# A change to a kernel

A Trainium2 kernel in raw Bass. Each change is traced through the code before it is run; then its result is given, and at the end why.

## The inputs

From the reference program:

~~~python
kernel_name = 'mk_adaln_ffn_d4_seqx_r4_04f6e2'
~~~

The reference program's inputs, by name, type and shape:

~~~text
x: float32 [2, 1024, 256]
itok_B_0_8: int32 [2]
itok_B_0_2: int32 [2]
itok_B_0_30: int32 [2]
itok_B_0_15: int32 [2]
L0_cond_W1: float32 [10, 256, 64]
L0_cond_b1: float32 [10, 64]
L0_cond_W2: float32 [10, 64, 256]
L0_cond_b2: float32 [10, 256]
L0_cond_gamma: float32 [10, 256]
L0_cond_beta: float32 [10, 256]
L0_ffn_Wr: float32 [256, 8]
L0_ffn_br: float32 [8]
L0_ffn_W1: float32 [8, 256, 1024]
L0_ffn_b1: float32 [8, 1024]
L0_ffn_W2: float32 [8, 1024, 256]
L0_ffn_b2: float32 [8, 256]
L1_cond_W1: float32 [256, 64]
L1_cond_b1: float32 [64]
L1_cond_v: float32 [64]
L1_ffn_W1: float32 [8, 256, 1024]
L1_ffn_b1: float32 [8, 1024]
L1_ffn_W2: float32 [8, 1024, 256]
L1_ffn_b2: float32 [8, 256]
L1_ffn_Wr: float32 [256, 8]
L1_ffn_br: float32 [8]
L2_cond_W: float32 [32, 256, 256]
L2_cond_b: float32 [32, 256]
L2_ffn_w_red: float32 [256, 16]
L2_ffn_wg: float32 [8, 16]
L2_ffn_W1: float32 [8, 256, 512]
L2_ffn_b1: float32 [8, 512]
L2_ffn_W2: float32 [8, 512, 256]
L2_ffn_b2: float32 [8, 256]
L3_cond_weight: float32 [16, 256, 256]
L3_cond_bias: float32 [16, 256]
L3_ffn_router_weight: float32 [32, 256]
L3_ffn_e_score_bias: float32 [32]
L3_ffn_gate_up_proj: float32 [32, 256, 256]
L3_ffn_down_proj: float32 [32, 256, 128]
L3_ffn_shared_gate_w: float32 [256, 256]
L3_ffn_shared_up_w: float32 [256, 256]
L3_ffn_shared_down_w: float32 [256, 256]
~~~

## The kernel

This version passes the check below. Parts that the changes do not touch are left out, as marked.

~~~python
import concourse.bass as bass
from concourse import mybir
from contextlib import ExitStack
F32 = mybir.dt.float32
F32R = mybir.dt.float32r
I32 = mybir.dt.int32
ALU = mybir.AluOpType
ACT = mybir.ActivationFunctionType
AX = mybir.AxisListType
P = 128
B, SEQ, D = 2, 1024, 256
NT = B * SEQ // P
TPB = SEQ // P
CH = 512
NC = B * SEQ // CH
TPC = CH // P
# ... lines 17 to 26 left out
E3 = 32
E3S = 34
SPARSE = (1, 2)
BT = 256
BTT = BT // P
BLOCKS = B * SEQ // BT + 8
STEPS = BLOCKS // 2
SCOLS = BLOCKS * BTT
PW = D + 2
NCAR = 2 * TPB
def build(nc, t):
    with ExitStack() as ctx:
        def sb(name, shape, dt=F32):
            return ctx.enter_context(nc.sbuf_tensor(name, shape, dt))
        def sem(name):
            return ctx.enter_context(nc.semaphore(name))
        X = sb("x_tok", [P, NT, D])
# ... lines 44 to 55 left out
        W1l = sb("w1_lo", [P, 2, KD * SUB], F32R)
# ... lines 57 to 61 left out
        SC = sb("scratch", [P, 8, CH])
        G = sb("gates", [P, NT, E3S + 1])
        IO = sb("iota_f32", [P, 64])
        RS16 = sb("reset16", [P, 8 * NT])
        SLOTf = sb("slot_f32", [P, NT])
        SLOT = sb("slot", [P, NT], I32)
        SLO = sb("slot_low", [P, NT], I32)
        SHI = sb("slot_high", [P, NT], I32)
        LANE = sb("lane", [P, P], I32)
# ... lines 71 to 75 left out
        B2B = sb("b2_block", [P, 2, D])
        BLK = [sb(f"blocks{L}", [1, 64], I32) for L in SPARSE]
# ... lines 78 to 81 left out
        ZW = [[x[:, 0:NT * D // 2], x[:, NT * D // 2:]] for x in (Zf, SCf)]
        WB1h, WB1l = (x[:, 0:NT * D].rearrange("p (b n) -> p b n", b=2) for x in (TBh, TBl))
        WB2h, WB2l = (x[:].rearrange("p k n -> p (k n)").rearrange("p (b n) -> p b n", b=2) for x in (TAh, TAl))
        OHL = TBh[:, 0:NT * P].rearrange("p (t j) -> p t j", j=P)
# ... lines 86 to 102 left out
        RW = [GR if L == 2 else 8 if L < 2 else E3 for L in range(4)]
# ... lines 104 to 110 left out
        SM = sb("small", [P, 8, NT])
# ... lines 112 to 124 left out
        RS = SC[:, 7, :]
# ... lines 126 to 196 left out
        s_gate = sem("gates")
# ... lines 198 to 222 left out
        s_used3 = sem("counts3_read")
        s_cnt3p = sem("counts3_ps")
        s_list3 = sem("list3")
        s_zd = sem("z_rows_stored")
# ... lines 227 to 233 stand in the diff
        s_add = sem("added")
        s_w1raw = [[sem(f"w1_raw{L}_{k}") for k in range(2)] for L in SPARSE]
        s_w1hi = [sem(f"w1_hi{L}") for L in SPARSE]
        s_w1sp = [sem(f"w1_split{L}") for L in SPARSE]
        s_w2raw = [[sem(f"w2_raw{L}_{k}") for k in range(2)] for L in SPARSE]
        s_w2hi = [sem(f"w2_hi{L}") for L in SPARSE]
        s_w2sp = [sem(f"w2_split{L}") for L in SPARSE]
        s_bb = [sem(f"b1_block{L}") for L in SPARSE]
        s_xb = [[sem(f"x_block{L}_{k}") for k in range(2)] for L in SPARSE]
# ... lines 243 to 246 left out
        s_yst = [[sem(f"y_stored{L}_{k}") for k in range(2)] for L in SPARSE]
# ... lines 248 to 257 left out
        def _(sp):
            sp.dma_start(IDS[0:1, 0:8], t["ids"]).then_inc(s_ids, 16)
            for c in range(NC):
                sp.dma_start(X[:, c * TPC:(c + 1) * TPC, :],
# ... lines 262 to 264 left out
            lang = [sp.value_load(IDS[0:1, b:b + 1], min_val=0, max_val=9) for b in range(B)]
            for b in range(B):
                sp.dma_start(W1r[:, b * KD * A0:(b + 1) * KD * A0].rearrange("p (k a) -> p k a", k=KD),
                             t["L0_cond_W1"][bass.ds(lang[b], 1), :, :].rearrange("o (k p) a -> p (o k) a", p=P)
                             ).then_inc(s_craw, 16)
                sp.dma_start(W1r[0:A0, 256 + b * D:256 + (b + 1) * D],
                             t["L0_cond_W2"][bass.ds(lang[b], 1), :, :].rearrange("o a d -> a (o d)")
                             ).then_inc(s_craw, 16)
            for b in range(B):
                sp.dma_start(CB0[:, b:b + 1], t["L0_cond_b1"][bass.ds(lang[b], 1), :].rearrange("o a -> a o")
                             ).then_inc(s_cb0, 16)
            for b in range(B):
                for n, name in enumerate(("L0_cond_b2", "L0_cond_gamma", "L0_cond_beta")):
                    sp.dma_start(HF[:, n, b * D:(b + 1) * D],
                                 t[name][bass.ds(lang[b], 1), :].broadcast_to([P, D])).then_inc(s_rows, 16)
            for L, name in enumerate(("L0_ffn_Wr", "L1_ffn_Wr", "L2_ffn_w_red", "L3_router_t")):
                sp.dma_start(Rr[L][:], t[name].rearrange("(k p) e -> p k e", p=P)).then_inc(s_small, 16)
            sp.dma_start(BR[0][:], t["L0_ffn_br"].unsqueeze(0).broadcast_to([P, 8])).then_inc(s_small, 16)
            sp.dma_start(BR[1][:], t["L1_ffn_br"].unsqueeze(0).broadcast_to([P, 8])).then_inc(s_small, 16)
            sp.dma_start(BR[3][:], t["L3_ffn_e_score_bias"].unsqueeze(0).broadcast_to([P, E3])).then_inc(s_small, 16)
# ... lines 285 to 287 left out
            sp.dma_start(CB1[:], t["L1_cond_b1"].unsqueeze(1)).then_inc(s_small, 16)
            sp.dma_start(V1[:], t["L1_cond_v"].unsqueeze(1)).then_inc(s_small, 16)
            sp.dma_start(WG[:, 0:GR], t["L2_ffn_wg"]).then_inc(s_small, 16)
            cat = [sp.value_load(IDS[0:1, 4 + b:5 + b], min_val=0, max_val=31) for b in range(B)]
            emb = [sp.value_load(IDS[0:1, 6 + b:7 + b], min_val=0, max_val=15) for b in range(B)]
            for b in range(B):
                sp.dma_start(CB3[:, b, :], t["L3_cond_b"][:, bass.ds(emb[b], 1), :].rearrange("p o k -> p (o k)")
                             ).then_inc(s_small, 16)
            def sub_weights(L, s):
                if L < 3:
                    sp.dma_start(W1r[:], t[f"L{L}_w1"][bass.ds(s, 1)].rearrange("o p f -> p (o f)")).then_inc(s_wraw[L], 16)
                    sp.dma_start(W2r[:], t[f"L{L}_w2"][bass.ds(s, 1)].rearrange("o p f -> p (o f)")).then_inc(s_wraw[L], 16)
                else:
                    sp.dma_start(W1r[:, 0:KD * D], t["L3_w1"][bass.ds(s, 1)].rearrange("o p f -> p (o f)")
                                 ).then_inc(s_wraw[L], 16)
                    sp.dma_start(W2r[:, 0:D], t["L3_w2"][bass.ds(s, 1)].rearrange("o p f -> p (o f)")
                                 ).then_inc(s_wraw[L], 16)
# ... lines 305 to 321 stand in the diff
                for c in range(NC):
                    sp.wait_ge(done, TPC * (c + 1))
                    sp.dma_start(ZD.rearrange("(t p) d -> p t d", p=P)[:, c * TPC:(c + 1) * TPC, :],
                                 Z[:, c * TPC:(c + 1) * TPC, :]).then_inc(s_zd, 16)
# ... lines 326 to 337 stand in the diff
                    sp.dma_start(W1r[:, b * KD * D:(b + 1) * KD * D].rearrange("p (k d) -> p k d", k=KD),
                                 t["L2_cond_W" if L == 0 else "L3_cond_weight"][bass.ds(row[b], 1), :, :]
                                 .rearrange("o (k p) d -> p (o k) d", p=P)).then_inc(s_craw, 16)
                for k in range(2):
                    sp.wait_ge(s_yst[L][k], steps * (16 * BTT))
# ... lines 343 to 346 left out
                if L == 0:
                    for b in range(B):
                        sp.dma_start(W2r[:, b * D:(b + 1) * D], t["L2_cond_b"][bass.ds(cat[b], 1), :]
                                     .broadcast_to([P, D])).then_inc(s_row, 16)
            for L in range(4):
                sp.wait_ge(s_csplit, L + 1)
                if L == 3:
                    sub_weights(3, E3)
                    sp.wait_ge(s_wsplit[3], 1)
                    sub_weights(3, E3 + 1)
                    sp.wait_ge(s_list3, 1)
                    steps = sp.value_load(L3G[0:1, 63:64], min_val=1, max_val=STEPS3)
                    with sp.Fori(2, E3S) as s:
                        with sp.If(s < steps * 2):
                            e = sp.value_load(L3W[0:1, bass.ds(s, 1)], min_val=0, max_val=E3S - 1)
# ... lines 362 to 375 left out
            for c in range(NC):
                sp.wait_ge(s_yfree[3], steps * (TPC * UPI) + max(0, YC - TPC * (NC - c - 1)))
                sp.dma_start(t["out"].rearrange("b (t p) d -> p (b t) d", p=P)[:, c * TPC:(c + 1) * TPC, :],
                             X[:, c * TPC:(c + 1) * TPC, :]).then_inc(s_out, 16)
            sp.wait_ge(s_out, 16 * NC)
        @block.gpsimd
        def _(gp):
            gp.dma_start(MODEi[:], t["L1_mode"].unsqueeze(0).broadcast_to([P, B])).then_inc(s_mode, 16)
# ... lines 384 to 387 left out
            gp.iota(LANE[:], [[1, P]], base=0, channel_multiplier=0).then_inc(s_const, 1)
# ... lines 389 to 414 left out
            gp.iota(SLOT[:], [[P, NT]], base=1, channel_multiplier=1).then_inc(s_const1, 1)
            gp.iota(TOKG[:], [[P, SCOLS]], base=B * SEQ + 1, channel_multiplier=1).then_inc(s_const1, 1)
            gp.wait_ge(s_rows, 16 * 3 * B)
            for n in range(NT):
                if n % TPC == 0:
                    gp.wait_ge(s_x[n // TPC], 16)
                gp.tensor_tensor(Z[:, n, :], X[:, n, :], HF[:, 0, n // TPB * D:(n // TPB + 1) * D], ALU.add).then_inc(s_xb2, 1)
# ... lines 422 to 427 left out
            def gather(L, i, k):
                q = i * 2 + k
                if i:
                    gp.wait_ge(s_xps[L], q - 1)
                for tt in range(BTT):
                    gp.indirect_dma_start(XB[:, k, tt, :], None, ZD,
                                          bass.IndirectOffsetOnAxis(ap=TOKG[:, q * BTT + tt:q * BTT + tt + 1], axis=0)
                                          ).then_inc(s_xb[L][k], 16)
# ... lines 436 to 445 stand in the diff
                    gp.wait_ge(s_yev[L], BTT * (q + 1) + tt + 1)
                    gp.indirect_dma_start(YD, bass.IndirectOffsetOnAxis(ap=TOKS[:, q * BTT + tt:q * BTT + tt + 1], axis=0),
                                          YB[:, k, tt, :], None).then_inc(s_yst[L][k], 16)
            for L in range(2):
                gp.wait_ge(s_tok, L + 1)
                gp.wait_ge(s_zd, 16 * NC * (L + 1))
                for k in range(2):
                    gather(L, 0, k)
                gp.wait_ge(s_list, L + 1)
                steps = gp.value_load(BLK[L][0:1, 63:64], min_val=1, max_val=STEPS)
# ... lines 456 to 477 stand in the diff
                nc.tensor.matmul(out, lh, rh, start=first, stop=False)
                nc.tensor.matmul(out, lh, rl, start=False, stop=False)
                return nc.tensor.matmul(out, ll, rh, start=False, stop=last)
            def transposes(n, src, ready, then=None):
                for c in range(NC):
# ... lines 483 to 491 left out
                    if then and c:
                        then(c - 1)
                if then:
                    then(NC - 1)
# ... lines 496 to 505 left out
            def logits(L):
                E = RW[L]
                for c in range(NC):
                    pe.wait_ge(s_lts, LT0[L] + c + 1)
                    for j in range(TPC):
                        n = c * TPC + j
                        last = nc.tensor.transpose(PS[:, 4, n * E:(n + 1) * E], LT[0:E, c, j * P:(j + 1) * P],
                                                   ident[0:E, 0:E])
                last.then_inc(s_lg, 1)
            def bias():
                pe.wait_ge(s_gate, 1)
                for n in range(NT):
                    last = nc.tensor.transpose(PS[0:8, 4 + n // TPC, (n % TPC) * P:(n % TPC + 1) * P],
                                               G[:, n, 0:8], ident[:])
                last.then_inc(s_gt, 1)
                pe.wait_ge(s_gts, 1)
                for n in range(NT):
                    if n >= 4:
                        pe.wait_ge(s_bu, n - 3)
                    nc.tensor.matmul(PS[:, 4 + n % 4, 0:D], SC[0:8, 4 + n // TPC, (n % TPC) * P:(n % TPC + 1) * P],
                                     B2[:], start=True, stop=True).then_inc(s_by, 1)
                pe.wait_ge(s_bu, NT)
            def ffn(L, gates):
                fh, fl = FEAT[L]
                def hidden(q, u):
                    s, c = (u // NC) % 2, u % NC
                    for f in range(FB):
                        if f == 0 and c == 0:
                            pe.wait_ge(s_wsplit[L], (q + NC) // NC if isinstance(q, int) else q[0] * 2 + u // NC + 1)
                        if not (isinstance(q, int) and q == 0):
                            pe.wait_ge(s_hhi[L], FB * (q[0] * UPI + u - 1) + f + 1)
                        for k in range(KD):
                            w = slice(k * SUB + f * P, k * SUB + (f + 1) * P)
# ... lines 539 to 542 left out
                def output(i, u):
                    s, c = u // NC, u % NC
                    pe.wait_ge(s_hlo[L], FB * (i * UPI + u + 1))
                    for j in range(TPC):
                        pe.wait_ge(s_yfree[L], TPC * (i * UPI + u) + j + 1)
                        for f in range(FB):
                            tok = slice(j * P, (j + 1) * P)
                            w = slice(f * D, (f + 1) * D)
# ... lines 551 to 565 left out
                step(steps - 1, True)
            def ranks(L):
                pe.wait_ge(s_oh, L + 1)
                nc.tensor.matmul(PS[:, 5, 0:8 * NT], TM[:, 0, :], SC[:, 3, 0:8 * NT], start=True, stop=True)
# ... lines 570 to 577 stand in the diff
            def blocks(L):
                NF = LAYERS[SPARSE[L]][1] // P
                def trans(i, k):
                    first = isinstance(i, int) and i == 0
                    pe.wait_ge(s_xb[L][k], i * (16 * BTT) + 16 * BTT)
                    if not first:
                        pe.wait_ge(s_xlo[L], i * 2 + k - 1)
                    for m in range(KD):
                        for tt in range(BTT):
# ... lines 587 to 589 left out
                def hidden(i, k, first=False):
                    q = i * 2 + k
                    pe.wait_ge(s_xlo[L], q + 1)
                    pe.wait_ge(s_w1sp[L], q + 1)
                    for f in range(NF):
                        if not first or f >= 4:
                            pe.wait_ge(s_hhi[SPARSE[L]], NF * q + f - 3)
                        out = PS[:, f % 4, (f // 4) * BT:(f // 4 + 1) * BT]
                        for m in range(KD):
                            w = slice((m * NF + f) * P, (m * NF + f + 1) * P)
                            last = mm3(out, WB1h[:, k, w], WB1l[:, k, w], XTh[:, k, m, :], XTl[:, k, m, :],
                                       m == 0, m == KD - 1)
                        last.then_inc(s_hps[SPARSE[L]], 1)
                def output(i, k):
                    q = i * 2 + k
                    pe.wait_ge(s_w2sp[L], q + 1)
                    pe.wait_ge(s_hlo[SPARSE[L]], NF // 2 * (q + 1))
                    for j in range(BTT):
                        pe.wait_ge(s_yev[L], BTT * q + j + 1)
                        for f in range(NF):
                            tok = slice((f % 2) * BT + j * P, (f % 2) * BT + (j + 1) * P)
                            w = slice(f * D, (f + 1) * D)
# ... lines 612 to 631 left out
            def ffn3():
                fh, fl = FEAT[3]
                def hidden(i, u, first=False):
                    s, c = (u // NC) % 2, u % NC
                    if c == 0:
                        pe.wait_ge(s_wsplit[3], 1 if first else i * 2 + u // NC + 1)
# ... lines 638 to 681 left out
            transposes("x0", X, lambda c: pe.wait_ge(s_x[c], 16))
# ... lines 683 to 826 left out
        def _(act):
# ... lines 828 to 845 left out
            def ffn(L, gates):
                func = LAYERS[L][2]
                BL = B1[L]
                def unit(i, u, first=False):
                    s, c = (u // NC), u % NC
                    for f in range(FB):
                        if first:
# ... lines 853 to 859 left out
                        act.activation(HF[:, f, :], PS[:, f, :], func, bias=b1)
                        act.activation(HTh[:, u % 2, f, :], PS[:, f, :], func, bias=b1).then_inc(s_hhi[L], 1)
                def step(i, final):
                    n = (2 if final else 3) * FB
                    act.wait_ge(s_hhi[L], FB * (i * UPI + 1))
                    act.activation(BS[:, 0:n], BL[:, bass.ds(i * 2 * FB, n)], ACT.Copy).then_inc(s_b1[L], 1)
# ... lines 866 to 874 left out
            def blocks(L):
                func = LAYERS[SPARSE[L]][2]
                NF = LAYERS[SPARSE[L]][1] // P
                N1 = KD * NF * P
                act.wait_ge(s_list, L + 1)
                steps = act.value_load(BLK[L][0:1, 63:64], min_val=1, max_val=STEPS)
                def weights(i, k):
                    q = i * 2 + k
                    slot = BLK[L][0:1, q:q + 1] if isinstance(q, int) else BLK[L][0:1, bass.ds(q, 1)]
                    e = act.value_load(slot, min_val=0, max_val=7)
                    if not isinstance(q, int):
# ... lines 886 to 891 stand in the diff
                    act.activation(WB1h[:, k, 0:N1], ZW[k][0][:, 0:N1], ACT.Copy).then_inc(s_w1hi[L], 1)
                def xt(i, k):
                    q = i * 2 + k
                    act.wait_ge(s_xps[L], q + 1)
                    if not isinstance(q, int):
                        act.wait_ge(s_hps[SPARSE[L]], NF * (q - 1))
                    act.activation(XTh[:, k].rearrange("p k n -> p (k n)"), PS[:, 6 + k, :], ACT.Copy).then_inc(s_xhi[L], 1)
                def hidden(i, k, first=False):
                    q = i * 2 + k
                    act.wait_ge(s_bb[L], q + 1)
                    for f in range(NF):
                        act.wait_ge(s_hps[SPARSE[L]], NF * q + f + 1)
                        if not first:
                            act.wait_ge(s_hlo[SPARSE[L]], NF // 2 * (q - 1) + f // 2 + 1)
                            act.wait_ge(s_yev[L], BTT * q)
                        b1 = BB[:, k, f:f + 1]
                        part = slice((f % 2) * BT, (f % 2 + 1) * BT)
                        ps = PS[:, f % 4, (f // 4) * BT:(f // 4 + 1) * BT]
                        act.activation(HF[:, f // 2, part], ps, func, bias=b1)
                        act.activation(HTh[:, k, f // 2, part], ps, func,
                                       bias=b1).then_inc(s_hhi[SPARSE[L]], 1)
# ... lines 913 to 918 left out
                with act.Fori(0, STEPS) as i:
                    with act.If(i + 1 < steps):
                        weights(i + 1, 0)
                    with act.If(i < steps):
                        hidden(i, 1)
                    with act.If(i + 1 < steps):
# ... lines 925 to 945 left out
            for c in range(NC):
# ... lines 947 to 953 left out
                act.activation(HTh[0:A0, c % 2, 0, :], PS[0:A0, 4 + c % 2, :], ACT.Relu,
                               bias=CB0[:, b:b + 1]).then_inc(s_chi, 1)
                if c >= 2:
                    act.wait_ge(s_var, c - 1)
                    half = slice((c - 2) * TPB, (c - 1) * TPB)
                    act.activation(SM[:, 0, half], SM[:, 0, half], ACT.Sqrt).then_inc(s_std, 1)
# ... lines 960 to 963 left out
            for c in range(NC):
                act.wait_ge(s_ch, CH0[1] + c + 1)
                act.activation(HF[0:A0, c, :], PS[0:A0, 4 + c % 2, :], ACT.Tanh, bias=CB1[:, 0:1]).then_inc(s_chf, 1)
# ... lines 967 to 979 left out
            def pooled(b, h):
                act.wait_ge(s_den, 2 * b + h + 1)
                for j in range(TPC):
                    n = b * TPB + h * TPC + j
                    act.activation(Z[:, n, :], PS[:, h * TPC + j, 0:D], ACT.Copy, scale=SM[:, 2, n:n + 1]).then_inc(s_z1, 1)
# ... lines 985 to 1000 left out
            def linear_cond(L):
                transposes(f"x{L}", TBhv)
                CB = CB3
                for g in range(KD * NC):
# ... lines 1005 to 1009 left out
                    act.activation(TAh[:, m, c * CH:(c + 1) * CH], PS[:, 4 + g % 4, :], ACT.Identity,
                                   bias=CB[:, c // 2, m:m + 1]).then_inc(s_chi, 1)
# ... lines 1012 to 1016 left out
            act.activation(SM[0:8, 4, 0:1], SM[0:8, 4, 0:1], ACT.Sqrt).then_inc(s_sq, 1)
# ... lines 1018 to 1022 left out
            exps(3, NT * E3)
            ffn3()
        @block.vector
        def _(dve):
            steps_done = [0]
            def link(ins):
                steps_done[0] += 1
                ins.then_inc(s_dve, 1)
                dve.wait_ge(s_dve, steps_done[0])
            def lo(out, full, hi):
                return nc.vector.tensor_tensor(out, full, hi.bitcast(F32), ALU.subtract)
            def transposes(n, dh, dl, chunk=None):
                for g in range(KD * NC) if chunk is None else range(KD * chunk, KD * chunk + KD):
                    c, k = g // KD, g % KD
                    dve.wait_ge(s_thi, TR0[n] + g + 1)
                    lo(dl[:, k, c * CH:(c + 1) * CH], PS[:, g % 4, :], dh[:, k, c * CH:(c + 1) * CH]).then_inc(s_tlo, 1)
            def cond_split(L, parts):
                dve.wait_ge(s_craw, CRAW[L])
                for rows, cols in parts:
                    link(nc.vector.tensor_copy(W1h[0:rows, 1, cols], W1r[0:rows, cols]))
                    last = lo(W1l[0:rows, 1, cols], W1r[0:rows, cols], W1h[0:rows, 1, cols])
                    link(last)
                dve.sem_inc(s_csplit, 1)
            def split_into(L, buf, s, after):
                n1, n2 = (KD * SUB, FB * D) if L < 3 else (KD * D, D)
                dve.wait_ge(s_wraw[L], s * 32 + 32)
                if after is not None:
                    dve.wait_ge(s_yfree[L], TPC + after)
                nc.vector.tensor_copy(W1h[:, buf, 0:n1], W1r[:, 0:n1]).then_inc(s_whi[L], 1)
                nc.vector.tensor_copy(W2h[:, buf, 0:n2], W2r[:, 0:n2]).then_inc(s_whi[L], 1)
                dve.wait_ge(s_whi[L], s * 2 + 1)
# ... lines 1054 to 1060 stand in the diff
                dve.wait_ge(s_lg, L + 1)
                if L < 2:
                    link(nc.vector.tensor_tensor(lg, ps, BR[L][:].unsqueeze(1).broadcast_to([P, NT, E]), ALU.add))
                else:
                    link(nc.vector.tensor_copy(lg, ps))
                link(nc.vector.tensor_reduce(SM[:, 5, :], lg, axis=AX.X, op=ALU.max))
                nc.vector.tensor_tensor(lg, lg, SM[:, 5, :].unsqueeze(2).broadcast_to([P, NT, E]),
                                        ALU.subtract).then_inc(s_sub, 1)
# ... lines 1069 to 1100 stand in the diff
                own, upto, even = (SC[:, 2, 256 + 8 * k:264 + 8 * k] for k in range(3))
                dve.wait_ge(s_rank, L + 1)
                link(nc.vector.tensor_copy(tot.rearrange(et, e=8),
                                           PS[:, 5, ET:2 * ET].rearrange("p (t e) -> p e t", e=8)))
                link(nc.vector.tensor_tensor_scan(cum, RS16[:], tot, 0.0, ALU.mult, ALU.add))
                count = cum.rearrange(et, e=8)[:, :, NT - 1:NT]
                link(nc.vector.tensor_scalar(even, IO[:, 0:8], float(BT), None, ALU.mult))
                link(nc.vector.tensor_tensor(cmp, count.broadcast_to([P, 8, 8]),
                                             even.unsqueeze(1).broadcast_to([P, 8, 8]), ALU.is_gt))
                link(nc.vector.tensor_reduce(own, cmp, axis=AX.X, op=ALU.add))
                link(nc.vector.tensor_tensor_scan(upto, ONE[:, 0:8], own, 0.0, ALU.mult, ALU.add))
                link(nc.vector.tensor_tensor(own, upto, own, ALU.subtract))
                link(nc.vector.tensor_tensor(off, cum, tot, ALU.subtract))
                link(nc.vector.scalar_tensor_tensor(off.rearrange(et, e=8), own.unsqueeze(2).broadcast_to([P, 8, NT]),
                                                    float(BT), off.rearrange(et, e=8), ALU.mult, ALU.add))
                link(nc.vector.tensor_tensor(tmp, PS[:, 5, 0:ET].rearrange("p (t e) -> p t e", e=8),
# ... lines 1117 to 1131 stand in the diff
                                             IO[0:1, 0:BLOCKS].unsqueeze(2).broadcast_to([1, BLOCKS, 8]), ALU.is_le))
                link(nc.vector.tensor_reduce(exp, hit, axis=AX.X, op=ALU.add))
                link(nc.vector.tensor_scalar(exp, exp, 7.0, None, ALU.min))
                link(nc.vector.tensor_copy(BLK[L][:, 0:BLOCKS], exp))
                link(nc.vector.tensor_scalar(even[0:1], IO[0:1, 0:8], 2.0, None, ALU.mult))
# ... lines 1137 to 1144 stand in the diff
                link(nc.vector.tensor_single_scalar(EMPTY[:], inv, 0.0, ALU.is_equal))
                link(nc.vector.tensor_tensor(EMPTY[:], EMPTY[:], DUMP[:], ALU.mult))
                link(nc.vector.scalar_tensor_tensor(TOKS[:], inv, -1.0, EMPTY[:], ALU.add, ALU.add))
                dve.sem_inc(s_tok, 1)
            def blocks(L):
                NF = LAYERS[SPARSE[L]][1] // P
                N1, N2 = KD * NF * P, NF * D
                dve.wait_ge(s_list, L + 1)
                steps = dve.value_load(BLK[L][0:1, 63:64], min_val=1, max_val=STEPS)
                def w1_lo(q, k):
                    dve.wait_ge(s_w1hi[L], q + 1)
                    lo(WB1l[:, k, 0:N1], ZW[k][0][:, 0:N1], WB1h[:, k, 0:N1]).then_inc(s_w1sp[L], 1)
                def w2_split(i, k):
                    q = i * 2 + k
                    dve.wait_ge(s_w2raw[L][k], i * 16 + 16)
                    nc.vector.tensor_copy(WB2h[:, k, 0:N2], ZW[k][1][:, 0:N2]).then_inc(s_w2hi[L], 1)
                    dve.wait_ge(s_w2hi[L], q + 1)
                    lo(WB2l[:, k, 0:N2], ZW[k][1][:, 0:N2], WB2h[:, k, 0:N2]).then_inc(s_w2sp[L], 1)
                def x_lo(q, k):
                    dve.wait_ge(s_xhi[L], q + 1)
                    lo(XTl[:, k].rearrange("p k n -> p (k n)"), PS[:, 6 + k, :],
                       XTh[:, k].rearrange("p k n -> p (k n)")).then_inc(s_xlo[L], 1)
                def lows(q, k):
                    for f in range(NF // 2):
                        dve.wait_ge(s_hhi[SPARSE[L]], NF * q + 2 * f + 2)
# ... lines 1170 to 1185 stand in the diff
                        w1_lo(i * 2 + 2, 0)
                    with dve.If(i < steps):
                        w2_split(i, 1)
                        lows(i * 2 + 1, 1)
                    with dve.If(i + 1 < steps):
                        x_lo(i * 2 + 2, 0)
                    with dve.If(i < steps):
                        outputs(i, 0)
                    with dve.If(i + 1 < steps):
                        w1_lo(i * 2 + 3, 1)
# ... lines 1196 to 1198 left out
                    with dve.If(i < steps):
                        outputs(i, 1)
            def add_back(L, n0, dh, dl):
                for c in range(NC + 1):
                    if c < NC:
                        dve.wait_ge(s_x[c], 16 * (L + 2))
                        for n in range(c * TPC, (c + 1) * TPC):
                            nc.vector.scalar_tensor_tensor(X[:, n, :], Z[:, n, :], SM[:, 1, n:n + 1], X[:, n, :],
# ... lines 1207 to 1209 left out
            def bias():
                for n in range(NT):
                    dve.wait_ge(s_by, n + 1)
                    nc.vector.tensor_tensor(X[:, n, :], PS[:, 4 + n % 4, 0:D], X[:, n, :], ALU.add).then_inc(s_bu, 1)
            def ffn(L, gates):
                def lows(i, u, first=False):
                    for f in range(FB):
                        dve.wait_ge(s_hhi[L], f + 1 if first else FB * (i * UPI + u) + f + 1)
                        lo(HTl[:, u % 2, f, :], HF[:, f, :], HTh[:, u % 2, f, :]).then_inc(s_hlo[L], 1)
                def gated(i, u):
                    c = u % NC
                    e = i
                    for j in range(TPC):
                        n = c * TPC + j
                        dve.wait_ge(s_y[L], TPC * (i * UPI + u) + j + 1)
                        nc.vector.scalar_tensor_tensor(X[:, n, :], PS[:, 4 + j, 0:D], G[:, n, bass.ds(e, 1)],
                                                       X[:, n, :], ALU.mult, ALU.add).then_inc(s_yfree[L], 1)
# ... lines 1227 to 1235 left out
                dve.sem_inc(s_yfree[L], TPC)
# ... lines 1237 to 1242 left out
            def ffn3():
                def mid(i, u):
# ... lines 1245 to 1249 left out
                    lo(HTl[:, u % 2, 0, :], HF[:, 2 + u % 2, :], HTh[:, u % 2, 0, :]).then_inc(s_hlo[3], 1)
                def gated(i, u, e):
                    c = u % NC
                    for j in range(TPC):
                        n = c * TPC + j
                        dve.wait_ge(s_y[3], TPC * (i * UPI + u) + j + 1)
                        nc.vector.scalar_tensor_tensor(X[:, n, :], PS[:, 4 + j, 0:D], G[:, n, bass.ds(e, 1)],
                                                       X[:, n, :], ALU.mult, ALU.add).then_inc(s_yfree[3], 1)
                split_into(3, 0, 0, None)
                dve.sem_inc(s_yfree[3], YC)
                dve.sem_inc(s_hm3, 2)
                link(nc.vector.memset(G[:, :, E3:E3S], 1.0))
                link(nc.vector.memset(G[:, :, E3S:E3S + 1], 0.0))
                lg, pr = softmax(3, E3)
                link(nc.vector.tensor_tensor(pr, pr, bc(SM[:, 7, :], E3), ALU.mult))
                link(nc.vector.tensor_tensor(lg, pr, BR[3][:].unsqueeze(1).broadcast_to([P, NT, E3]), ALU.add))
                mid(0, 0)
                for n in range(NT):
                    last = nc.vector.max(SC[:, 4, n * 8:(n + 1) * 8], lg[:, n, :])
                link(last)
                mid(0, 1)
                gated(0, 0, E3)
                split_into(3, 1, 1, YC - TPC)
                bar = SC[:, 4, 0:NT * 8].rearrange("p (t e) -> p t e", e=8)[:, :, TOP_K - 1:TOP_K].broadcast_to([P, NT, E3])
                eq = SC[:, 2, :].rearrange("p (t e) -> p t e", e=E3)
                run = SC[:, 3, :].rearrange("p (t e) -> p t e", e=E3)
                gt = SC[:, 5, :].rearrange("p (t e) -> p t e", e=E3)
# ... lines 1277 to 1283 stand in the diff
                nc.vector.tensor_reduce(SC[:, 6, 0:E3], run.rearrange("p t e -> p e t"), axis=AX.X,
                                        op=ALU.add).then_inc(s_cnt3, 1)
                dve.wait_ge(s_cnt3, 1)
                mid(0, 2)
                gated(0, 1, E3)
                link(nc.vector.tensor_tensor(run, run, pr, ALU.mult))
                link(nc.vector.tensor_reduce(SM[:, 5, :], run, axis=AX.X, op=ALU.add))
                link(nc.vector.tensor_scalar(SM[:, 6, :], SM[:, 5, :], 1e-12, None, ALU.max))
                link(nc.vector.reciprocal(SM[:, 7, :], SM[:, 6, :]))
                link(nc.vector.tensor_tensor(G[:, :, 0:E3], run, bc(SM[:, 7, :], E3), ALU.mult))
                mid(0, 3)
                gated(0, 2, E3)
                mid(0, 4)
                gated(0, 3, E3)
                used, place, val = (SC[0:1, 7, 64 * k:64 * k + E3] for k in range(3))
                wl, gl, inuse = (SC[0:1, 7, 192 + 64 * k:192 + 64 * k + E3S] for k in range(3))
                num = SC[0:1, 7, 384:385]
                hit = Z[0:1, 0:5, :].rearrange("p a c -> p (a c)")[:, 0:E3S * E3].rearrange("p (i e) -> p i e", e=E3)
                dve.wait_ge(s_cnt3p, 1)
                link(nc.vector.tensor_single_scalar(used, PS[0:1, 5, 0:E3], 0.0, ALU.is_gt))
                dve.sem_inc(s_used3, 1)
                link(nc.vector.tensor_tensor_scan(place, ONE[0:1, 0:E3], used, 0.0, ALU.mult, ALU.add))
                link(nc.vector.tensor_scalar(num, place[:, E3 - 1:E3], 2.0, None, ALU.add))
                link(nc.vector.tensor_tensor(place, place, used, ALU.subtract))
                link(nc.vector.tensor_scalar(place, place, 2.0, None, ALU.add))
                link(nc.vector.tensor_tensor(val, used, IO[0:1, 0:E3], ALU.mult))
                link(nc.vector.tensor_tensor(hit, IO[0:1, 0:E3S].unsqueeze(2).broadcast_to([1, E3S, E3]),
                                             place.unsqueeze(1).broadcast_to([1, E3S, E3]), ALU.is_equal))
                link(nc.vector.tensor_tensor(hit, hit, val.unsqueeze(1).broadcast_to([1, E3S, E3]), ALU.mult))
                link(nc.vector.tensor_reduce(wl, hit, axis=AX.X, op=ALU.add))
                link(nc.vector.tensor_scalar(wl[:, 0:2], IO[0:1, 0:2], float(E3), None, ALU.add))
                mid(0, 5)
                gated(0, 4, E3 + 1)
# ... lines 1317 to 1355 left out
            def adapter_lo(c):
                dve.wait_ge(s_chi, CHI0[0] + c + 1)
                lo(HTl[0:A0, c % 2, 0, :], HF[0:A0, 3, :], HTh[0:A0, c % 2, 0, :]).then_inc(s_clo, 1)
            def variances(b):
                bs = slice(b * TPB, (b + 1) * TPB)
                dve.wait_ge(s_aggr, (b + 1) * TPB)
                nc.vector.tensor_scalar(SM[:, 0, bs], MV[:, bs, 1], LN_EPS, None, ALU.add).then_inc(s_var, 1)
# ... lines 1363 to 1391 left out
            for L in range(4):
                link(nc.vector.tensor_copy(Rh[L][:], Rr[L][:]))
                lo(Rl[L][:], Rr[L][:], Rh[L][:]).then_inc(s_rsplit, 1)
# ... lines 1395 to 1397 left out
            lg, pr = softmax(0, 8)
# ... lines 1399 to 1415 left out
            nc.vector.tensor_tensor(G[:, :, 0:8], term, pr, ALU.mult).then_inc(s_gate, 1)
# ... lines 1417 to 1419 left out
            dve.sem_inc(s_clo, 1)
# ... lines 1421 to 1424 left out
            dve.sem_inc(s_xr, 1)
# ... lines 1426 to 1491 left out
            def args(b, h):
# ... lines 1493 to 1495 left out
                for j in range(TPC):
                    n = h * TPC + j
                    last = nc.vector.scalar_tensor_tensor(SC[:, 4 + h, j * P:(j + 1) * P], row[:, n * P:(n + 1) * P],
                                                          SM[:, 0, b * TPB + n:b * TPB + n + 1], DM[:, b, :],
                                                          ALU.subtract, ALU.max)
                last.then_inc(s_arg, 1)
            def carry_out(b):
                row = SC[0:NCAR, 2 * b:2 * b + 2, :].rearrange("p a (t j) -> p (a t) j", j=P)
                dve.wait_ge(s_sc_sb, B)
                nc.vector.scalar_tensor_tensor(E2a.rearrange("p (t j) -> p t j", j=P), row, CM[:, b, 3:4],
                                               M2[:].unsqueeze(2).broadcast_to([NCAR, TPB, P]),
                                               ALU.subtract, ALU.max).then_inc(s_e2a, 1)
            def weights_lo(b, h):
                dve.wait_ge(s_phi, 2 * b + h + 1)
                lo(HTl[:, b, h, :], HF[:, h, :], HTh[:, b, h, :]).then_inc(s_plo, 1)
            def normalize(b, h):
                dve.wait_ge(s_pmm, 2 * b + h + 1)
                bs = slice(b * TPB + h * TPC, b * TPB + (h + 1) * TPC)
                link(nc.vector.tensor_tensor(SM[:, 4, bs], PS[:, h * TPC:(h + 1) * TPC, D], SM[:, 3, bs], ALU.mult))
                nc.vector.reciprocal(SM[:, 2, bs], SM[:, 4, bs]).then_inc(s_den, 1)
            scans(0)
            for b in range(B):
# ... lines 1518 to 1521 left out
                lo(E1l[:, b], E1a[:, b], E1h[:, b]).then_inc(s_e1l, 1)
# ... lines 1523 to 1526 left out
                lo(CARl[:, b, :], PS[0:NCAR, 7, 0:PW], CARh[:, b, :]).then_inc(s_carl, 1)
                dve.wait_ge(s_e2h, b + 1)
                lo(E2l[:, b], E2a, E2h[:, b]).then_inc(s_e2l, 1)
                weights_lo(b, 1)
                if b + 1 < B:
                    scans(b + 1)
                normalize(b, 0)
# ... lines 1534 to 1540 stand in the diff
                add_back(1, f"x{L}", TBhv, TBlv)
                for g in range(KD * NC):
                    c, m = g // KD, g % KD
                    dve.wait_ge(s_chi, CHI0[L] + g + 1)
                    lo(TAl[:, m, c * CH:(c + 1) * CH], HF[:, g % 4, :], TAh[:, m, c * CH:(c + 1) * CH]).then_inc(s_clo, 1)
            link(nc.vector.tensor_tensor(WG[:, GR:2 * GR], WG[:, 0:GR], WG[:, 0:GR], ALU.mult))
            nc.vector.tensor_reduce(SM[0:8, 4, 0:1], WG[:, GR:2 * GR], axis=AX.X, op=ALU.add).then_inc(s_ss, 1)
            cond_split(2, [(P, slice(0, B * KD * D))])
# ... lines 1549 to 1555 left out
            transposes("z2", TAh, TAl)
            dve.wait_ge(s_sq, 1)
            link(nc.vector.tensor_scalar(SM[0:8, 4, 1:2], SM[0:8, 4, 0:1], 1e-4, None, ALU.max))
            link(nc.vector.reciprocal(SM[0:8, 4, 2:3], SM[0:8, 4, 1:2]))
            nc.vector.tensor_scalar(WG[:, 2 * GR:3 * GR], WG[:, 0:GR], SM[0:8, 4, 2:3], None, ALU.mult).then_inc(s_wgn, 1)
# ... lines 1561 to 1567 stand in the diff
def kernel(**inputs):
    import numpy as np
    import concourse.bacc as bacc
    from concourse.bass_utils import run_bass_kernel_spmd
    a = {k: np.asarray(v) for k, v in inputs.items()}
# ... lines 1573 to 1580 left out
    for L, (E, F, _) in enumerate(LAYERS):
        w1, w2 = a[f"L{L}_ffn_W1"], a[f"L{L}_ffn_W2"]
        if L in SPARSE:
            ins[f"L{L}_w1"] = w1.reshape(E, KD, P, F).transpose(0, 2, 1, 3).reshape(E, P, KD * F)
            ins[f"L{L}_w2"] = w2.reshape(E, F // P, P, D).transpose(0, 2, 1, 3).reshape(E, P, F // P * D)
            ins[f"L{L}_b1_t"] = a[f"L{L}_ffn_b1"].reshape(E * F // P, P).T
            continue
        ins[f"L{L}_w1"] = w1.reshape(E, KD, P, F // SUB, SUB).transpose(0, 3, 2, 1, 4).reshape(-1, P, KD * SUB)
        ins[f"L{L}_w2"] = w2.reshape(E, F // SUB, FB, P, D).transpose(0, 1, 3, 2, 4).reshape(-1, P, FB * D)
        ins[f"L{L}_b1_t"] = a[f"L{L}_ffn_b1"].reshape(E * F // P, P).T
# ... lines 1591 to 1607 left out
~~~

## The check

Each version is built for the chip and then run in the instruction-level simulator with its race detector on. The run must end, and the outputs must be finite and agree with the reference within bounds. A version can fail by a data race, a semaphore race, a deadlock, NaN or inf, wrong values, a read of memory that it has not written, or a refusal by the build. The simulator fills memory that was never written with NaN and refuses most reads of bytes that still belong to an earlier tile.

## Change 1, to the kernel above

~~~diff
--- before.py
+++ after.py
@@ -227,7 +227,8 @@
         s_inv = sem("slots_onehot")
         s_invp = sem("slot_tokens_ps")
         s_tok = sem("slot_tokens")
-        s_b2 = [sem(f"b2_block{L}") for L in SPARSE]
+        s_b2 = [[sem(f"b2_block{L}_{k}") for k in range(2)] for L in SPARSE]
+        s_yb = [sem(f"y_buffer{L}") for L in SPARSE]
         s_oh = sem("onehot")
         s_rank = sem("ranks")
         s_list = sem("block_list")
@@ -305,17 +306,18 @@
             def block_weights(L):
                 F = LAYERS[SPARSE[L]][1]
                 w1, w2 = t[f"L{SPARSE[L]}_w1"], t[f"L{SPARSE[L]}_w2"]
-                def load(i, k):
+                def expert(i, k):
                     q = i * 2 + k
-                    first = isinstance(i, int)
-                    e = sp.value_load(BLK[L][0:1, q:q + 1] if first else BLK[L][0:1, bass.ds(q, 1)],
-                                      min_val=0, max_val=7)
-                    if not first:
-                        sp.wait_ge(s_w1sp[L], q - 1)
+                    return sp.value_load(BLK[L][0:1, q:q + 1] if isinstance(q, int) else BLK[L][0:1, bass.ds(q, 1)],
+                                         min_val=0, max_val=7)
+                def load_w1(i, k, e):
+                    if not isinstance(i, int):
+                        sp.wait_ge(s_w1sp[L], i * 2 + k - 1)
                     sp.dma_start(ZW[k][0][:, 0:KD * F], w1[bass.ds(e, 1)].rearrange("o p f -> p (o f)")
                                  ).then_inc(s_w1raw[L][k], 16)
-                    if not first:
-                        sp.wait_ge(s_w2sp[L], q - 1)
+                def load_w2(i, k, e):
+                    if not isinstance(i, int):
+                        sp.wait_ge(s_w2sp[L], i * 2 + k - 1)
                     sp.dma_start(ZW[k][1][:, 0:KD * F], w2[bass.ds(e, 1)].rearrange("o p f -> p (o f)")
                                  ).then_inc(s_w2raw[L][k], 16)
                 done = s_z1 if L == 0 else s_z2
@@ -326,12 +328,19 @@
                 sp.wait_ge(s_list, L + 1)
                 steps = sp.value_load(BLK[L][0:1, 63:64], min_val=1, max_val=STEPS)
                 sp.wait_ge(s_zd, 16 * NC * (L + 1))
-                load(0, 0)
-                load(0, 1)
+                first = [expert(0, k) for k in range(2)]
+                load_w1(0, 0, first[0])
+                for k in range(2):
+                    sp.wait_ge(s_xb[L][k], 16 * BTT)
+                load_w1(0, 1, first[1])
+                for k in range(2):
+                    load_w2(0, k, first[k])
                 with sp.Fori(0, STEPS) as i:
                     with sp.If(i + 1 < steps):
                         for k in range(2):
-                            load(i + 1, k)
+                            e = expert(i + 1, k)
+                            load_w1(i + 1, k, e)
+                            load_w2(i + 1, k, e)
                 sp.wait_ge(s_xps[L], steps * 2)
                 row = cat if L == 0 else emb
                 for b in range(B):
@@ -436,10 +445,11 @@
             def bias(L, i, k):
                 q = i * 2 + k
                 e = gp.value_load(BLK[L][0:1, q:q + 1], min_val=0, max_val=7)
-                if i:
-                    gp.wait_ge(s_yst[L][k], 16 * BTT * i)
                 gp.dma_start(B2B[:, k, :], t[f"L{SPARSE[L]}_ffn_b2"][bass.ds(e, 1), :].broadcast_to([P, D])
-                             ).then_inc(s_b2[L], 16)
+                             ).then_inc(s_b2[L][k], 16)
+            def buffer_left(L, i, k):
+                gp.wait_ge(s_yst[L][k], 16 * BTT * i)
+                gp.sem_inc(s_yb[L], 1)
             def scatter(L, i, k):
                 q = i * 2 + k
                 for tt in range(BTT):
@@ -456,22 +466,29 @@
                 with gp.If(steps > 1):
                     for k in range(2):
                         gather(L, 1, k)
-                bias(L, 0, 0)
+                for k in range(2):
+                    bias(L, 0, k)
+                gp.sem_inc(s_yb[L], 2)
                 for i in range(STEPS):
                     if i + 2 < STEPS:
                         with gp.If(steps > i + 2):
                             gather(L, i + 2, 0)
                     with gp.If(steps > i):
-                        bias(L, i, 1)
+                        if i:
+                            buffer_left(L, i, 1)
                         scatter(L, i, 0)
-                    if i + 2 < STEPS:
-                        with gp.If(steps > i + 2):
-                            gather(L, i + 2, 1)
                     if i + 1 < STEPS:
                         with gp.If(steps > i + 1):
                             bias(L, i + 1, 0)
+                            if i + 2 < STEPS:
+                                with gp.If(steps > i + 2):
+                                    gather(L, i + 2, 1)
+                            buffer_left(L, i + 1, 0)
                     with gp.If(steps > i):
                         scatter(L, i, 1)
+                    if i + 1 < STEPS:
+                        with gp.If(steps > i + 1):
+                            bias(L, i + 1, 1)
         @block.tensor
         def _(pe):
             def mm3(out, lh, ll, rh, rl, first, last):
@@ -570,8 +587,9 @@
                 nc.tensor.matmul(PS[:, 5, 8 * NT:16 * NT], ONE[:], SC[:, 3, 0:8 * NT],
                                  start=True, stop=True).then_inc(s_rank, 1)
             def slot_tokens(L):
-                pe.wait_ge(s_inv, L + 1)
                 for n in range(NT):
+                    if n % TPC == 0:
+                        pe.wait_ge(s_inv, (1 + NC) * L + n // TPC + 2)
                     last = nc.tensor.matmul(PS[:, 5, 16 * NT:16 * NT + SCOLS], OHL[:, n, :], OHH[:, n, :],
                                             start=n == 0, stop=n == NT - 1)
                 last.then_inc(s_invp, 1)
@@ -886,6 +904,8 @@
                         act.wait_ge(s_hhi[SPARSE[L]], NF * (q - 1))
                         act.wait_ge(s_bb[L], q)
                     act.activation(BB[:, k, 0:NF], B1[SPARSE[L]][:, bass.ds(e * NF, NF)], ACT.Copy).then_inc(s_bb[L], 1)
+                    if isinstance(q, int) and q == 1:
+                        return
                     if not isinstance(q, int):
                         act.wait_ge(s_hps[SPARSE[L]], NF * (q - 1))
                     act.wait_ge(s_w1raw[L][k], i * 16 + 16)
@@ -1054,7 +1074,7 @@
                 lo(W1l[:, buf, 0:n1], W1r[:, 0:n1], W1h[:, buf, 0:n1])
                 dve.wait_ge(s_whi[L], s * 2 + 2)
                 lo(W2l[:, buf, 0:n2], W2r[:, 0:n2], W2h[:, buf, 0:n2]).then_inc(s_wsplit[L], 1)
-            def softmax(L, E, meanwhile=None):
+            def softmax(L, E, meanwhile=None, then=None):
                 lg = SC[:, 0, 0:NT * E].rearrange("p (t e) -> p t e", e=E)
                 pr = SC[:, 1, 0:NT * E].rearrange("p (t e) -> p t e", e=E)
                 ps = PS[:, 4, 0:NT * E].rearrange("p (t e) -> p t e", e=E)
@@ -1069,32 +1089,38 @@
                 if meanwhile:
                     dve.wait_ge(s_sub, L + 1)
                     meanwhile(lg)
+                if then:
+                    then()
                 dve.wait_ge(s_exp, L + 1)
                 link(nc.vector.tensor_reduce(SM[:, 6, :], pr, axis=AX.X, op=ALU.add))
                 link(nc.vector.reciprocal(SM[:, 7, :], SM[:, 6, :]))
                 return lg, pr
             def bc(col, E):
                 return col.unsqueeze(2).broadcast_to([P, NT, E])
-            def running(E):
-                link(nc.vector.memset(RS, 1.0))
-                link(nc.vector.memset(RS.rearrange("p (t e) -> p t e", e=E)[:, :, 0:1], 0.0))
-                link(nc.vector.tensor_tensor_scan(SC[:, 3, 0:NT * E], RS[:, 0:NT * E], SC[:, 2, 0:NT * E],
+            def resets(rs, E):
+                link(nc.vector.memset(rs, 1.0))
+                link(nc.vector.memset(rs.rearrange("p (t e) -> p t e", e=E)[:, :, 0:1], 0.0))
+            def running(rs, E):
+                link(nc.vector.tensor_tensor_scan(SC[:, 3, 0:NT * E], rs, SC[:, 2, 0:NT * E],
                                                   0.0, ALU.mult, ALU.add))
             def top1(L):
                 eq = SC[:, 2, 0:NT * 8].rearrange("p (t e) -> p t e", e=8)
                 run = SC[:, 3, 0:NT * 8].rearrange("p (t e) -> p t e", e=8)
+                resets(SC[:, 3, 256:256 + NT * 8], 8)
                 def choose(lg):
                     link(nc.vector.tensor_single_scalar(eq, lg, 0.0, ALU.is_equal))
-                    running(8)
+                    running(SC[:, 3, 256:256 + NT * 8], 8)
                     link(nc.vector.scalar_tensor_tensor(run, run, 1.0, eq, ALU.is_equal, ALU.mult))
                     dve.sem_inc(s_oh, 1)
-                lg, pr = softmax(L, 8, choose)
+                softmax(L, 8, choose, lambda: order(L - 1))
+                pr = SC[:, 1, 0:NT * 8].rearrange("p (t e) -> p t e", e=8)
                 link(nc.vector.tensor_tensor(pr, pr, bc(SM[:, 7, :], 8), ALU.mult))
-                nc.vector.tensor_tensor(G[:, :, 0:8], run, pr, ALU.mult).then_inc(s_gate, 1)
+                link(nc.vector.tensor_tensor(G[:, :, 0:8], run, pr, ALU.mult))
+                link(nc.vector.tensor_reduce(SM[:, 1, :], G[:, :, 0:8], axis=AX.X, op=ALU.add))
             def order(L):
                 ET = 8 * NT
                 pick = SC[:, 3, 0:ET].rearrange("p (t e) -> p t e", e=8)
-                tot, cum, off = (SC[:, 0, k * ET:(k + 1) * ET] for k in range(3))
+                tot, cum, off = (SC[:, 5, k * ET:(k + 1) * ET] for k in range(3))
                 et = "p (e t) -> p e t"
                 tmp = SC[:, 2, 0:ET].rearrange("p (t e) -> p t e", e=8)
                 cmp = SC[:, 2, ET:ET + 64].rearrange("p (e k) -> p e k", k=8)
@@ -1117,15 +1143,18 @@
                                              off.rearrange("p (e t) -> p t e", e=8), ALU.add))
                 link(nc.vector.tensor_tensor(tmp, tmp, pick, ALU.mult))
                 link(nc.vector.tensor_reduce(SLOTf[:], tmp, axis=AX.X, op=ALU.add))
-                link(nc.vector.tensor_scalar(SLOTf[:], SLOTf[:], -1.0, None, ALU.add))
-                link(nc.vector.tensor_copy(SLOT[:], SLOTf[:]))
+                link(nc.vector.tensor_scalar(SLOT[:], SLOTf[:], -1.0, None, ALU.add))
                 nc.vector.tensor_single_scalar(SHI[:], SLOT[:], 7, ALU.arith_shift_right)
                 link(nc.vector.tensor_single_scalar(SLO[:], SLOT[:], P - 1, ALU.bitwise_and))
-                high = SC[:, 1, 0:NT * SCOLS].rearrange("p (t j) -> p t j", j=SCOLS)
-                nc.vector.tensor_tensor(OHL, LANE[:].unsqueeze(1).broadcast_to([P, NT, P]), bc(SLO[:], P), ALU.is_equal)
+                high = SC[:, 4, 0:NT * SCOLS].rearrange("p (t j) -> p t j", j=SCOLS)
                 link(nc.vector.tensor_tensor(high, LANE[:, 0:SCOLS].unsqueeze(1).broadcast_to([P, NT, SCOLS]),
                                              bc(SHI[:], SCOLS), ALU.is_equal))
                 nc.vector.tensor_tensor(OHH, high, bc(ID[:], SCOLS), ALU.mult).then_inc(s_inv, 1)
+                for c in range(NC):
+                    n = slice(c * TPC, (c + 1) * TPC)
+                    nc.vector.tensor_tensor(OHL[:, n, :], LANE[:].unsqueeze(1).broadcast_to([P, TPC, P]),
+                                            SLO[:, n].unsqueeze(2).broadcast_to([P, TPC, P]),
+                                            ALU.is_equal).then_inc(s_inv, 1)
                 hit = SC[0:1, 2, 288:288 + BLOCKS * 8].rearrange("p (b e) -> p b e", e=8)
                 exp = SC[0:1, 2, 424:424 + BLOCKS]
                 link(nc.vector.tensor_tensor(hit, upto[0:1].unsqueeze(1).broadcast_to([1, BLOCKS, 8]),
@@ -1137,8 +1166,8 @@
                 link(nc.vector.tensor_scalar(even[0:1], even[0:1], upto[0:1, 7:8], None, ALU.is_lt))
                 link(nc.vector.tensor_reduce(exp[:, 0:1], even[0:1], axis=AX.X, op=ALU.add))
                 nc.vector.tensor_copy(BLK[L][:, 63:64], exp[:, 0:1]).then_inc(s_list, 1)
-                dve.wait_ge(s_gate, SPARSE[L] + 1)
-                link(nc.vector.tensor_reduce(SM[:, 1, :], G[:, :, 0:8], axis=AX.X, op=ALU.add))
+            def slot_tokens(L):
+                ET = 8 * NT
                 inv = PS[:, 5, 2 * ET:2 * ET + SCOLS]
                 dve.wait_ge(s_invp, L + 1)
                 nc.vector.tensor_scalar(TOKG[:], inv, -1.0, 0.0, ALU.add, ALU.max)
@@ -1170,16 +1199,19 @@
                         lo(HTl[:, k, f, :], HF[:, f, :], HTh[:, k, f, :]).then_inc(s_hlo[SPARSE[L]], 1)
                 def outputs(i, k):
                     q = i * 2 + k
-                    dve.wait_ge(s_b2[L], 16 * 2 * (i + 1))
+                    dve.wait_ge(s_yb[L], q + 1)
+                    dve.wait_ge(s_b2[L][k], 16 * (i + 1))
                     for j in range(BTT):
                         dve.wait_ge(s_y[SPARSE[L]], BTT * q + j + 1)
                         nc.vector.tensor_tensor(YB[:, k, j, :], PS[:, 4 + j, 0:D], B2B[:, k, :], ALU.add).then_inc(s_yev[L], 1)
                 dve.sem_inc(s_yev[L], BTT)
                 w1_lo(0, 0)
                 x_lo(0, 0)
+                dve.wait_ge(s_w1raw[L][1], 16)
+                nc.vector.tensor_copy(WB1h[:, 1, 0:N1], ZW[1][0][:, 0:N1]).then_inc(s_w1hi[L], 1)
+                w1_lo(1, 1)
                 w2_split(0, 0)
                 lows(0, 0)
-                w1_lo(1, 1)
                 x_lo(1, 1)
                 with dve.Fori(0, STEPS) as i:
                     with dve.If(i + 1 < steps):
@@ -1277,7 +1309,8 @@
                 nc.vector.tensor_tensor(gt, lg, bar, ALU.is_gt)
                 link(nc.vector.tensor_tensor(eq, lg, bar, ALU.is_equal))
                 link(nc.vector.tensor_reduce(SM[:, 5, :], gt, axis=AX.X, op=ALU.add))
-                running(E3)
+                resets(RS, E3)
+                running(RS, E3)
                 link(nc.vector.tensor_tensor(run, run, bc(SM[:, 5, :], E3), ALU.add))
                 link(nc.vector.scalar_tensor_tensor(run, run, float(TOP_K), eq, ALU.is_le, ALU.mult))
                 link(nc.vector.tensor_tensor(run, run, gt, ALU.add))
@@ -1534,7 +1567,7 @@
                 normalize(b, 1)
             transposes("z1", TAh, TAl)
             top1(1)
-            order(0)
+            slot_tokens(0)
             blocks(0)
             def linear_cond(L):
                 cond_split(L, [(P, slice(0, B * KD * D))])
@@ -1561,7 +1594,7 @@
             dve.wait_ge(s_wgt, 1)
             nc.vector.tensor_copy(WGT[:], PS[0:GR, 5, 0:8]).then_inc(s_wgs, 1)
             top1(2)
-            order(1)
+            slot_tokens(1)
             blocks(1)
             linear_cond(3)
             ffn3()
~~~

### Trace

1. Hunks in order.
   - `s_b2` is split per k, and `s_yb` is new.
   - SP: `load` becomes `expert`/`load_w1`/`load_w2`, and a wait on `s_xb[L][k]` stands between the first W1 load and the rest.
   - GpSimd: `bias` loses its wait, `buffer_left` is new, and the step order changes.
   - PE `slot_tokens`: four staged waits on `s_inv`.
   - ACT `weights`: returns after the BB copy for q = 1.
   - DVE `softmax`/`resets`/`running`/`top1`: `order(L - 1)` now runs inside the softmax, `s_gate` is dropped there, and the SM row 1 sum moves.
   - `order`: `tot`/`cum`/`off` move to SC row 5 and `high` to row 4. SLOT is written directly, and OHL in four parts.
   - `slot_tokens` is split off from `order`.
   - `outputs` waits on `s_yb` and `s_b2[L][k]`. The DVE prologue makes WB1h for q = 1.
   - `running(E3)` gets a separate reset. The callers are renamed.

2. B2B. Does `bias(L, i+1, 0)` overwrite a row still being read? It follows `scatter(L, i, 0)`, which waits `s_yev >= BTT * (q + 1) + tt + 1`. With BTT = 2 and q = 0 the last wait is 4: the initial 2 plus both adds of q = 0. Both reads of B2B[:, 0] are done. `bias(i+1, 1)` follows `scatter(i, 1)` likewise. Each `s_b2[L][k]` gets 16 per trip and the wait is 16*(i+1), so two DMAs no longer share a count. Closed.

3. `s_yb`. It starts at 2, for q = 0 and 1. Trip 0 adds 1 after `s_yst[L][0] >= 32`, giving 3 for `outputs(1, 0)`, which waits q+1 = 3. Trip 1 adds 1 after `s_yst[L][1] >= 32`, giving 4 for q = 3. The last trip (i = 7) only does `buffer_left(L, 7, 1)`, count 16 for q = 15. All increments come from one queue in order, each before the scatter it could block. `gather(i+2, 1)` also stood before `bias(i+1, 0)` in the old order, so it holds back no later output than before. No cycle shows.

4. `s_inv`. Per layer there are 1 + NC = 5 increments. PE waits 5L + c + 2: for L = 0 these are 2, 3, 4, 5, and for L = 1 they are 7 to 10. OHH takes the first count and the OHL parts the next four, all by DVE in order. The first matmul at 2 has OHH and OHL tokens 0 to 3. `high` is 16*32 = 512 columns, exactly one SC row.

5. `order` inside the softmax. Does it overwrite `lg` (SC row 0), which ACT may still read, or `pr` (row 1), which ACT writes? `tot`, `cum` and `off` now use row 5 and `high` row 4, so neither is touched. `resets` uses row 3 columns 256 to 383, while PE `ranks` reads columns 0 to 127. Row 2 held `eq`, already consumed. SLOT takes whole numbers, so the int32 output is exact.

6. SC as weight buffer. `s_list` now rises before the softmax ends, and ZW[1] is SC. Does a load hit `pr` too early? `load_w1(0, 1)` follows both `s_xb[L][k] >= 32`. Those gathers follow `s_tok`, which DVE raises in `slot_tokens`, after the G product and the SM sum. `load_w1(0, 0)` writes only Z, after `s_zd`. A second gather needs `s_xps`, so it cannot fill the 32. This ordering holds.

7. SM row 1 and `s_gate`. The printed PE wait is `pe.wait_ge(s_gate, 1)`, met by layer 0's gate; the DVE wait is removed. The sum follows a linked G write.

8. WB1h for q = 1. ACT used to make every increment of `s_w1hi`. Now ACT returns for q = 1 and DVE does
   `dve.wait_ge(s_w1raw[L][1], 16)`, `tensor_copy(WB1h[:, 1, 0:N1], ...)`.then_inc(s_w1hi[L], 1), then `w1_lo(1, 1)` with `dve.wait_ge(s_w1hi[L], 2)`.
   The intended count is 1 from ACT (q = 0) and 1 from DVE (q = 1). Can ACT's q = 2 increment arrive before DVE's?

9. Chain for ACT `weights(1, 0)`, q = 2.
   - `s_hhi >= NF` and `s_bb >= 2` come from ACT's own work.
   - `s_hps >= NF` needs PE `hidden(0, 0)`, which needs `s_xlo >= 1` and `s_w1sp >= 1`: DVE's `x_lo(0, 0)` and `w1_lo(0, 0)`, both before the new copy.
   - `s_w1raw[L][0] >= 32` needs SP `load_w1(1, 0)`, whose wait is `s_w1sp >= 2 + 0 - 1 = 1`, again DVE's first `w1_lo`.
   - ACT `hidden(0, 0, first=True)` skips the `s_hlo` and `s_yev` waits.
   None needs DVE's q = 1 copy.

10. Does SP's issue order help? `load_w1(0, 1)` is issued before `load_w1(1, 0)`, but the Trainium skill's page "DMA: Bandwidth & Descriptors" says that completion is not FIFO per issuing engine. Even with the first landed, DVE's copy is not ordered before ACT's copy. So `s_w1hi` can go 1 (ACT q = 0), 2 (ACT q = 2) while DVE's copy is in flight, and the wait for 2 passes on the wrong increment.

11. What follows? `w1_lo(1, 1)` would read WB1h[:, 1] without its own copy's completion. The page "VectorE: DVE Perf Modes" states that the pipeline flush does not make a same-engine read-after-write safe and that a semaphore removes the stale read. This wait was that semaphore. PE `hidden(0, 1)` leans on `s_w1sp >= 2`, and thus on it too.

12. Could a left-out ACT prologue line (913 to 918) order it? The printed bodies of `weights`, `xt` and `hidden` with first set wait only on `s_w1raw`, `s_xps`, `s_hps`, `s_bb` and the like, never on the DVE copy. Trip i = 0 runs `weights(1, 0)` when steps > 1. At least 8 blocks of 256 are needed for 2048 tokens, so steps is at least 4 and the branch is taken.

13. The buffers, gates and the new SP order hold. One semaphore now has two unordered incrementers near a wait for 2. No deadlock or wrong index stands ahead of it. The forecast is a semaphore race on `s_w1hi`, with a data race on WB1h as its shadow. What is left open is whether the left-out prologue hides a closing wait.

Verdict before the run: it fails with a semaphore race (chance of passing: 24 in 100).

### Result

The version failed with a semaphore race.

~~~text
SemaphoreRace: Activation (I-7181) increments semaphore 220:w1_hi1 from 2 to 3 and is not ordered after DVE (I-9199)'s wait for it >= 2, which can be met by DVE (I-9197) (incremented it to 2) and also by this update: on hardware the wait may pass after either.
~~~

## Trying a fix

Steps 8 to 11 found this: `w1_hi1` is `s_w1hi[0]`, I-9197 is DVE's q = 1 copy, I-9199 is its wait in `w1_lo(1, 1)`, and I-7181 is ACT's q = 2 increment. The q = 1 split needs a private completion wait; later totals must stay unchanged.

~~~diff
--- before.py
+++ after.py
@@ -1209,6 +1209,7 @@
                 x_lo(0, 0)
                 dve.wait_ge(s_w1raw[L][1], 16)
-                nc.vector.tensor_copy(WB1h[:, 1, 0:N1], ZW[1][0][:, 0:N1]).then_inc(s_w1hi[L], 1)
-                w1_lo(1, 1)
+                link(nc.vector.tensor_copy(WB1h[:, 1, 0:N1], ZW[1][0][:, 0:N1]))
+                dve.sem_inc(s_w1hi[L], 1)
+                lo(WB1l[:, 1, 0:N1], ZW[1][0][:, 0:N1], WB1h[:, 1, 0:N1]).then_inc(s_w1sp[L], 1)
                 w2_split(0, 0)
                 lows(0, 0)
~~~

`link` waits on `s_dve`, so ACT cannot satisfy the q = 1 wait. The `sem_inc` keeps the total for q = 2 at 3; ACT's q = 3 increment follows through `s_w1sp` >= 2, PE `hidden(0, 1)` and `s_hps`. No semaphore is added. The risks are mixed increments on `s_w1hi` at that later wait, and a hazard in the moved `order` or SC rows that this fault hid. Chance of passing: 77 in 100.

The patched version passed the check.

The pass shows that the simulator reported no race on the paths that it ran; the patched version was not run on a chip. It cures the fault: ACT cannot raise `s_dve`. No overlap or part of the change is given up. The cause's "later totals must stay unchanged" holds only while `w1_lo` waits for `q + 1`; another count with adjusted waits would also do. The other hunks were not tested alone. No other printed place needs this repair.

## Why change 1 failed

A wait for at least a count is safe from an increment that it did not count, and that could meet it in place of a counted one, only when that increment is ordered after the wait, or after the increments that the wait counted. The race message applies this rule. Before the change ACT made each `s_w1hi` increment in its queue order, so its q = 2 increment followed the q = 1 copy that the wait for 2 guarded. On a chip an early pass could let the `lo` read stale WB1h (not run).

The trace in hindsight. Steps 8 to 11 decided it, and they hold. Step 9 took `hidden(0, 0, first=True)` from left-out lines, and step 13 left the unseen ACT prologue open; the message settles that nothing there orders the pair. The data race on WB1h that step 13 called a shadow is not reported. The patched version keeps the new `s_yb`, `s_inv` and SC row changes, so its pass in the simulator agrees with steps 2 to 7.

To carry over. When one of a semaphore's increments moves to another engine, check for each wait on a count that every increment it does not count is ordered after the wait or after the increments that it counts, and see whether that wait also guards a same-engine read-after-write.
